# A change to a kernel

A Trainium2 kernel in raw Bass. Each change is traced through the code before it is run; then its result is given, and at the end why.

## The inputs

From the reference program:

~~~python
kernel_name = 'mk_recurrent_d1_jaxref_r4_88aa77'
~~~

The reference program's inputs, by name, type and shape:

~~~text
L0_attn_x_bld: float32 [4, 1024, 256]
L0_attn_Wq: float32 [256, 16, 64]
L0_attn_Wkv_down: float32 [256, 64]
L0_attn_Wk_up: float32 [64, 16, 64]
L0_attn_Wv_up: float32 [64, 16, 64]
L0_attn_Wout: float32 [16, 64, 256]
L0_ffn_wqkv: float32 [2, 256, 1536]
L0_ffn_q_scale: float32 [2, 64]
L0_ffn_k_scale: float32 [2, 64]
L0_ffn_wo: float32 [2, 512, 256]
L0_ffn_ln_g: float32 [2, 256]
L0_ffn_ln_b: float32 [2, 256]
L0_ffn_w1: float32 [2, 256, 1364]
L0_ffn_b1: float32 [2, 1364]
L0_ffn_w2: float32 [2, 682, 256]
L0_ffn_b2: float32 [2, 256]
~~~

## The kernel

This version passes the check below. Parts that the changes do not touch are left out, as marked.

~~~python
from contextlib import ExitStack
import numpy as np
import concourse.bass as bass
from concourse import mybir
F32 = mybir.dt.float32
F32R = mybir.dt.float32r
ALU = mybir.AluOpType
ACT = mybir.ActivationFunctionType
AX_X = mybir.AxisListType.X
P = 128
B, N, D = 4, 1024, 256
KD = D // P
NT = N // P
CH = 512
NC = N // CH
SB = 4
QN = SB * NC
TC = CH // P
DH = 64
LH = 8
LP = LH // 2
INNER = LH * DH
# ... lines 23 to 27 left out
GH = 16
GP = GH // 2
# ... lines 30 to 47 left out
def semaphores(nc, ctx, prefix, names):
    return {n: ctx.enter_context(nc.semaphore(prefix + n)) for n in names.split()}
def clear(nc, sems):
    with nc.Block() as block:
        @block.gpsimd
        def _(pool):
            for sem in sems.values():
                pool.sem_clear(sem)
def three(pe, out, pairs, start=True, stop=True):
    last, n = None, len(pairs)
    for i, (wh, wl, xh, xl) in enumerate(pairs):
        pe.matmul(out, wh, xh, start=start and i == 0, stop=False)
        pe.matmul(out, wh, xl, start=False, stop=False)
        last = pe.matmul(out, wl, xh, start=False, stop=stop and i == n - 1)
    return last
def setup(nc, ident, ones, eps, s):
    with nc.Block() as block:
        @block.gpsimd
        def _(pool):
            pool.memset(ident[:, :], 0.0).then_inc(s["const"], 1)
            pool.memset(ones[:, :], 1.0 / D).then_inc(s["const"], 1)
            pool.memset(eps[:, :], EPS).then_inc(s["const"], 1)
# ... lines 70 to 74 left out
def layernorm_tokens(dve, s, xtok, xn, bst, mv, dev, rstd):
    dve.wait_ge(s["x_in"], 16)
    for t in range(NT):
        dve.bn_stats(bst[:, t, :], xtok[:, t, :]).then_inc(s["stats"], 1)
    for t in range(NT):
        dve.wait_ge(s["stats"], t + 1)
        dve.bn_aggr(mv[:, t, :], bst[:, t, :]).then_inc(s["moments"], 1)
    dve.wait_ge(s["dev"], 1)
    dve.reciprocal(rstd[:, :], dev[:, :]).then_inc(s["rstd"], 1)
    dve.wait_ge(s["rstd"], 1)
    for t in range(NT):
        dve.tensor_scalar(xn[:, t, :], xtok[:, t, :], mv[:, t, 0:1], rstd[:, t:t + 1],
                          ALU.subtract, ALU.mult).then_inc(s["xn"], 1)
def deviations(act, s, mv, dev, eps):
    act.wait_ge(s["moments"], NT)
    act.activation(dev[:, :], mv[:, :, 1], ACT.Sqrt, bias=eps[:, :]).then_inc(s["dev"], 1)
def transpose_tokens(pe, s, xn, ps, ident):
    for kt in range(KD):
        for c in range(NC):
            for t in range(TC):
                g = c * TC + t
                pe.wait_ge(s["xn"], g + 1)
# ... lines 97 to 103 stand in the diff
        xtok = sb("n_xtok", [P, NT, D])
        xn = sb("n_xn", [P, NT, D])
        xT = sb("n_xT", [P, KD, N])
        bst = sb("n_bst", [P, NT, 6])
        mv = sb("n_mv", [P, NT, 2])
        dev = sb("n_dev", [P, NT])
        rstd = sb("n_rstd", [P, NT])
        with nc.Fori(0, B) as b:
            with nc.Block() as block:
                @block.sync
                def _(sp):
# ... lines 115 to 123 stand in the diff
                @block.tensor
                def _(pe):
                    transpose_tokens(pe, s, xn, ps, ident)
                @block.scalar
                def _(act):
                    deviations(act, s, mv, dev, eps)
                    for i in range(KD * NC):
                        act.wait_ge(s["xnT"], i + 1)
                        act.activation(xT[:, i // NC, (i % NC) * CH:(i % NC + 1) * CH], ps[:, i, :],
                                       ACT.Copy).then_inc(s["copied"], 1)
            clear(nc, s)
def stage_l(nc, A, state, ident, ones, eps, ps):
    (wqkv, q_scale, k_scale, wo, ln_g, ln_b, w1, b1, w2, b2, rot) = A
    with ExitStack() as ctx:
        sb = lambda n, sh, dt=F32: ctx.enter_context(nc.sbuf_tensor(n, sh, dt))
# ... lines 139 to 141 left out
        W2_hi, W2_lo = two("l_w2", [P, HT, D])
        Wo_hi, Wo_lo = two("l_wo", [P, LP, D])
# ... lines 144 to 169 left out
        SP = sb("l_sp", [P, 4, 2, 2 * P])
        mn = sb("l_mn", [P, 4, 2])
        ls = sb("l_ls", [P, 2, LH])
        rl = sb("l_rl", [P, 2, LH])
        PT = sb("l_pt", [P, 3, CH])
        rbs = sb("l_rbs", [P, 2, CH])
        ctxf = sb("l_ctxf", [P, 2, CH])
# ... lines 177 to 202 left out
        def layer_block(block, b):
# ... lines 204 to 206 left out
            BT = 3
# ... lines 208 to 210 left out
            BP = 3
            BC = 5
# ... lines 213 to 224 left out
            def copy_turned(eng, u):
                slots, _ = keys(u)
                k = len(slots) * P
                src = ps[:, BP + u % 2, :].rearrange("p (h k) -> p h k", h=2)[:, :, 0:k]
                dst = PT[:, u % 3, :].rearrange("p (h k) -> p h k", h=2)[:, :, 0:k]
# ... lines 230 to 234 left out
            def _(sp):
                def load(q):
                    c = q % NC
                    src = groups[bass.ds(b, 1), q // NC, :, :, max(c * CH - 1, 0):(c + 1) * CH]
# ... lines 239 to 250 left out
            def _(pe):
                def proj(g):
# ... lines 253 to 260 left out
                    for i in range(3):
                        cols = slice(i * INNER, (i + 1) * INNER)
                        tok = slice(t * P, (t + 1) * P)
# ... lines 264 to 282 left out
                def scores(u):
# ... lines 284 to 292 left out
                    slots, _ = keys(u)
# ... lines 294 to 303 left out
                def turn_p(u):
# ... lines 305 to 309 left out
                    slots, _ = keys(u)
# ... lines 311 to 316 left out
                def weigh(u):
# ... lines 318 to 324 left out
                    slots, _ = keys(u)
# ... lines 326 to 332 left out
                def spread(g):
                    pe.wait_ge(s["rl"], g + 1)
                    if g % TC:
                        pe.wait_ge(s["rbs"], g)
                    elif g:
                        pe.wait_ge(s["xout"], KD * (g // TC))
                    for j in range(LP):
                        for h in range(2):
                            last = pe.matmul(ps[64 * h:64 * h + 64, BR, j * P:(j + 1) * P],
                                             rl[:, g % 2, 2 * j + h:2 * j + h + 1].to_broadcast([P, DH]), ident[:, :],
                                             start=True, stop=True, skip_group_check=True)
                    last.then_inc(s["rb"], 1)
# ... lines 345 to 428 left out
            def _(act):
# ... lines 430 to 455 left out
                def exps(u):
                    j, g = u % LP, u // LP
                    slots, _ = keys(u)
                    n = P * len(slots)
                    if j == 0 and g >= 2:
                        act.wait_ge(s["rl"], g - 1)
                    for h in range(2):
                        act.wait_ge(s["ttr"], 2 * u + h + 1)
                        act.activation(SP[:, u % 4, h, 0:n], SP[:, u % 4, h, 0:n], ACT.Exp, bias=mn[:, u % 4, h:h + 1],
                                       scale=-1.0, accum_out=ls[:, g % 2, 2 * j + h:2 * j + h + 1]).then_inc(s["ex"], 1)
# ... lines 466 to 470 left out
                def copy_r(g):
                    act.wait_ge(s["rb"], g + 1)
                    if g >= 2:
                        act.wait_ge(s["ctx"], g - 1)
                    if g >= TC and g % TC < 2:
                        act.wait_ge(s["u"], HT * (g // TC))
                    act.activation(rbs[:, g % 2, :], ps[:, BR, :], ACT.Copy).then_inc(s["rbs"], 1)
# ... lines 478 to 518 left out
            def _(dve):
# ... lines 520 to 567 left out
                def masked(u):
                    j, g = u % LP, u // LP
                    slots, mk = keys(u)
                    n = P * len(slots)
                    dve.wait_ge(s["sc"], u + 1)
                    if u >= 4:
                        dve.wait_ge(s["tr"], u - 3)
                    if j == 0:
                        dve.wait_ge(s["nrn"], g + 1)
                    for h in range(2):
                        dve.tensor_tensor_reduce(SP[:, u % 4, h, 0:n], ps[:, BS + u % 3, h * n:(h + 1) * n], mk,
                                                 nrn[:, g % NT, 2 * j + h:2 * j + h + 1], BIG, ALU.add, ALU.min,
                                                 mn[:, u % 4, h:h + 1]).then_inc(s["ttr"], 1)
# ... lines 581 to 585 left out
                def recip(g):
                    dve.wait_ge(s["ex"], 2 * LP * (g + 1))
                    if g >= 2:
                        dve.wait_ge(s["rb"], g - 1)
                    dve.reciprocal(rl[:, g % 2, :], ls[:, g % 2, :]).then_inc(s["rl"], 1)
                def normalise(g):
                    q, t = g // TC, g % TC
                    dve.wait_ge(s["pv"], LP * (g + 1))
                    dve.wait_ge(s["rbs"], g + 1)
                    if g >= 2:
                        dve.wait_ge(s["clo"], g - 1)
                    if q and t == 0:
                        dve.wait_ge(s["w2"], KD * q)
                    dve.tensor_tensor(ctxf[:, g % 2, :], ps[:, BC + g % 2, :], rbs[:, g % 2, :], ALU.mult).then_inc(s["ctx"], 1)
                    dve.wait_ge(s["ctx"], g + 1)
                    dve.tensor_copy(ah[:, 0:LP, t * P:(t + 1) * P], ctxf[:, g % 2, :].rearrange("p (j k) -> p j k", j=LP)
                                    ).then_inc(s["chi"], 1)
                def residual(q):
                    for k in range(KD):
                        dve.wait_ge(s["wo"], KD * q + k + 1)
                        row = xw[:, q % NC, k, 1:CH + 1]
                        dve.tensor_tensor(row, ps[:, BO + k, :], row, ALU.add).then_inc(s["xw"], 1)
                    dve.wait_ge(s["xw"], KD * (q + 1))
                    if q % NC < NC - 1:
                        dve.tensor_copy(xw[:, q % NC + 1, 1, 0:1], xw[:, q % NC, 1, CH:CH + 1]).then_inc(s["xcol"], 1)
# ... lines 611 to 685 left out
            def _(pool):
                for q in range(-1, QN):
                    if q >= 0:
                        for t in range(TC):
                            g = q * TC + t
                            pool.wait_ge(s["chi"], g + 1)
                            cols = slice(t * P, (t + 1) * P)
# ... lines 693 to 709 left out
        with nc.Fori(0, DEPTH) as l:
            one = lambda t: t[bass.ds(l, 1)]
            with nc.Block() as block:
                @block.sync
                def _(sp):
# ... lines 715 to 736 left out
                def _(pool):
# ... lines 738 to 745 left out
                    for i in range(2):
                        for h in range(2):
# ... lines 748 to 751 left out
                            pool.tensor_tensor(rotS[:, i, :, h * H2:(h + 1) * H2], st_r[:, :, 3 * i + 1 + h, :],
                                               other, ALU.mult).then_inc(w["tab"], 1)
# ... lines 754 to 760 left out
                    pool.wait_ge(w["masked"], 3)
                @block.tensor
                def _(pe):
# ... lines 764 to 772 left out
                def _(dve):
# ... lines 774 to 776 left out
                    dve.tensor_tensor(b1c[0:HW, :, 0:HT - 1], b1c[0:HW, :, 0:HT - 1], bias[0:HW, :, 0:HT - 1], ALU.add
                                      ).then_inc(w["biased"], 1)
                    dve.tensor_tensor(b1c[0:HREM, :, HT - 1], b1c[0:HREM, :, HT - 1], bias[0:HREM, :, HT - 1],
                                      ALU.add).then_inc(w["biased"], 1)
                    for k in range(KD):
                        dve.tensor_scalar(st_1[k], st_1[k], lg[:, k:k + 1], None, ALU.mult).then_inc(w["scaled"], 1)
# ... lines 783 to 786 left out
                    parts += [(W2_hi[0:HW, 0:HT - 1, :], W2_lo[0:HW, 0:HT - 1, :], st_2[0:HW, 0:HT - 1, :])]
                    parts += [(W2_hi[0:HREM, HT - 1, :], W2_lo[0:HREM, HT - 1, :], st_2[0:HREM, HT - 1, :])]
                    dve.wait_ge(w["scaled"], KD)
                    for hi, lo, src in parts:
                        dve.tensor_copy(hi, src).then_inc(w["hi"], 1)
                        n_hi += 1
                        dve.wait_ge(w["hi"], n_hi)
                        dve.tensor_tensor(lo, src, hi, ALU.subtract).then_inc(w["lo"], 1)
                    dve.wait_ge(w["lo"], len(parts))
                    dve.wait_ge(w["biased"], 2)
            clear(nc, w)
            with nc.Fori(0, B // SB) as b:
# ... lines 799 to 805 stand in the diff
        two = lambda n, sh: (sb(n + "_hi", sh, F32R), sb(n + "_lo", sh, F32R))
        Gh, Gl = two("g_wq", [P, KD, GH * DH])
        Oh, Ol = two("g_wo", [P, GP, D])
# ... lines 809 to 815 stand in the diff
        latf = sb("g_latf", [DH, N])
        latV = sb("g_latV", [P, NT, DH])
        qst = sb("g_q", [P, GH, CH], F32R)
        SP = sb("g_sp", [P, 2, 4, N])
        PT = sb("g_pt", [P, 4, CH])
        rbs = sb("g_rbs", [P, 2, 2 * P])
# ... lines 822 to 836 stand in the diff
        HD_ = GH * DH
        wq_s = sflat[:, 0:KD * HD_].rearrange("p (k n) -> p k n", k=KD)
        wk_s = sflat[0:DH, 2048:2048 + HD_]
        wv_s = sflat[0:DH, 3072:3072 + HD_]
        wo_s = sflat[:, 4096:4096 + GP * D].rearrange("p (j n) -> p j n", j=GP)
        wqT = sflat[:, 6144:6144 + GP * D].rearrange("p (j n) -> p j n", j=GP)
        wkT = xflat[:, 0:GP * DH].rearrange("p (j n) -> p j n", j=GP)
        wvT = xflat[:, 512:512 + GP * DH].rearrange("p (j n) -> p j n", j=GP)
        kd_s = xflat[:, 1024:1024 + KD * DH].rearrange("p (k n) -> p k n", k=KD)
        with nc.Block() as block:
            @block.sync
            def _(sp):
                for dst, src in ((wq_s, Wq.rearrange("(k p) h d -> p k (h d)", p=P)),
                                 (wk_s, Wk_up.rearrange("c h d -> c (h d)")),
                                 (wv_s, Wv_up.rearrange("c h d -> c (h d)")),
                                 (wo_s, Wout.rearrange("h d o -> (h d) o").rearrange("(j p) o -> p j o", p=P)),
                                 (kd_s, Wkv_down.rearrange("(k p) c -> p k c", p=P))):
                    sp.dma_start(dst, src).then_inc(w["load"], 16)
            @block.gpsimd
            def _(pool):
# ... lines 857 to 862 left out
            def _(pe):
# ... lines 864 to 874 left out
                pe.wait_ge(w["copied"], 6)
# ... lines 876 to 890 left out
            def _(dve):
                dve.wait_ge(w["load"], 16 * 5)
                for i in range(2):
                    dve.tensor_copy(Kh[:, :, i * DH:(i + 1) * DH], kd_s).then_inc(w["khi"], 1)
                dve.wait_ge(w["khi"], 2)
                for i in range(2):
                    dve.tensor_tensor(Kl[:, :, i * DH:(i + 1) * DH], kd_s, Kh[:, :, i * DH:(i + 1) * DH],
                                      ALU.subtract).then_inc(w["klo"], 1)
                dve.wait_ge(w["tq"], 1)
                for i in range(4):
                    dve.tensor_copy(wqT[:, 2 * i:2 * i + 2, :], ps[:, i, :].rearrange("p (j n) -> p j n", j=2)
                                    ).then_inc(w["copied"], 1)
                for i, dst in enumerate((wkT, wvT)):
                    dve.wait_ge(w["tk"], i + 1)
                    dve.tensor_copy(dst, ps[:, 4 + i, :].rearrange("p (j n) -> p j n", j=GP)).then_inc(w["copied"], 1)
                for k in range(KD):
                    for a in range(2):
                        i = 2 * k + a
                        dve.wait_ge(w["g"], i + 1)
                        view = lambda t: t[:, k, :].rearrange("p (j a n) -> p j a n", j=GP, a=2)[:, :, a, :]
                        src = ps[:, i, :].rearrange("p (j n) -> p j n", j=GP)
                        dve.tensor_scalar(view(Gh), src, DH ** -0.5, None, ALU.mult).then_inc(w["ghi"], 1)
                        dve.wait_ge(w["ghi"], i + 1)
                        dve.scalar_tensor_tensor(out=view(Gl), in0=src, scalar=DH ** -0.5, in1=view(Gh),
                                                 op0=ALU.mult, op1=ALU.subtract).then_inc(w["glo"], 1)
                for a in range(2):
                    dve.wait_ge(w["o"], a + 1)
                    rows = slice(64 * a, 64 * a + 64)
                    for i in range(4):
                        src = ps[rows, 4 * a + i, :].rearrange("p (j n) -> p j n", j=2)
                        dve.tensor_copy(Oh[rows, 2 * i:2 * i + 2, :], src).then_inc(w["hi"], 1)
                        dve.wait_ge(w["hi"], 4 * a + i + 1)
                        dve.tensor_tensor(Ol[rows, 2 * i:2 * i + 2, :], src, Oh[rows, 2 * i:2 * i + 2, :],
                                          ALU.subtract).then_inc(w["lo"], 1)
                dve.wait_ge(w["lo"], 8)
                dve.wait_ge(w["klo"], 2)
# ... lines 927 to 946 stand in the diff
                                     xtok[:, c * TC:(c + 1) * TC, :]).then_inc(s["out"], 16)
# ... lines 948 to 984 stand in the diff
                    def turn(u, k):
                        n = first[u] + k
                        if k == 0:
# ... lines 988 to 1062 stand in the diff
                        if h == 0 and u >= 2:
                            act.wait_ge(s["rl"], u - 1)
                        act.activation(SP[:, u % 2, h, 0:n], SP[:, u % 2, h, 0:n], ACT.Exp, bias=mn[:, u % 2, h:h + 1],
                                       scale=-1.0, accum_out=ls[:, u % 2, h:h + 1]).then_inc(s["ex"], 1)
                    def copy(u, k):
                        n = first[u] + k
                        if n % 2:
# ... lines 1070 to 1131 stand in the diff
                        if u >= 2:
# ... lines 1133 to 1185 stand in the diff
        ones = ctx.enter_context(nc.sbuf_tensor("ones", [P, P], F32))
# ... lines 1187 to 1195 stand in the diff
def kernel(**inputs):
    import numpy as _np
    import concourse.bacc as _bacc
    from concourse import mybir as _mybir
    from concourse.bass_utils import run_bass_kernel_spmd as _run
    nc = _bacc.Bacc("TRN2", target_bir_lowering=False, num_devices=1)
    arrays, args = {}, []
    for name in _INS:
        a = _np.ascontiguousarray(inputs[name])
        arrays[f"in_{name}_dram"] = a
        args.append(nc.dram_tensor(f"in_{name}_dram", a.shape, _mybir.dt.from_np(a.dtype), kind="ExternalInput").ap())
    rot = rotary_tables()
    arrays["rotary_dram"] = rot
    args.append(nc.dram_tensor("rotary_dram", rot.shape, _mybir.dt.from_np(rot.dtype), kind="ExternalInput").ap())
    args.append(nc.dram_tensor("out_0_dram", (B, N, D), _mybir.dt.float32, kind="ExternalOutput").ap())
# ... lines 1211 to 1213 left out
~~~

## The check

Each version is built for the chip and then run in the instruction-level simulator with its race detector on. The run must end, and the outputs must be finite and agree with the reference within bounds. A version can fail by a data race, a semaphore race, a deadlock, NaN or inf, wrong values, a read of memory that it has not written, or a refusal by the build. The simulator fills memory that was never written with NaN and refuses most reads of bytes that still belong to an earlier tile.

## Change 1, to the kernel above

~~~diff
--- before.py
+++ after.py
@@ -97,7 +97,7 @@
                 last = pe.transpose(ps[:, kt * NC + c, t * P:(t + 1) * P], xn[:, g, kt * P:(kt + 1) * P],
                                     ident[:, :])
             last.then_inc(s["xnT"], 1)
-def stage_n(nc, x, state, ident, eps, ps):
+def stage_n(nc, x, xnorm, state, ident, eps, ps):
     with ExitStack() as ctx:
         sb = lambda n, sh, dt=F32: ctx.enter_context(nc.sbuf_tensor(n, sh, dt))
         s = semaphores(nc, ctx, "n_", "x_in stats moments dev rstd xn xnT copied out")
@@ -115,9 +115,10 @@
                     sp.dma_start(xtok[:, :, :], x[bass.ds(b, 1)].rearrange("b (t p) d -> p (b t) d", p=P)
                                  ).then_inc(s["x_in"], 16)
                     sp.wait_ge(s["copied"], KD * NC)
-                    sp.dma_start(state[bass.ds(b, 1)].rearrange("b p k n -> p (b k) n"), xT[:, :, :]
-                                 ).then_inc(s["out"], 16)
-                    sp.wait_ge(s["out"], 16)
+                    for dst in (xnorm, state):
+                        sp.dma_start(dst[bass.ds(b, 1)].rearrange("b p k n -> p (b k) n"), xT[:, :, :]
+                                     ).then_inc(s["out"], 16)
+                    sp.wait_ge(s["out"], 16 * 2)
                 @block.vector
                 def _(dve):
                     layernorm_tokens(dve, s, xtok, xn, bst, mv, dev, rstd)
@@ -799,7 +800,7 @@
                 with nc.Block() as block:
                     layer_block(block, b)
                 clear(nc, s)
-def stage_g(nc, x, A, state, out, ident, eps, ps):
+def stage_g(nc, x, A, xnorm, state, out, ident, ps):
     Wq, Wkv_down, Wk_up, Wv_up, Wout = A
     with ExitStack() as ctx:
         sb = lambda n, sh, dt=F32: ctx.enter_context(nc.sbuf_tensor(n, sh, dt))
@@ -809,7 +810,7 @@
         Kh, Kl = two("g_wk", [P, KD, 2 * DH])
         mask = sb("g_mask", [P, N])
         xtok = sb("g_xtok", [P, NT, D])
-        xn = sb("g_xn", [P, NT, D])
+        xn = sb("g_xn", [P, KD, N])
         xnh, xnl = two("g_xn2", [P, KD, N])
         fT = sb("g_fT", [P, KD, N])
         lath, latl = two("g_lat", [P, N])
@@ -822,15 +823,11 @@
         ctxf = sb("g_ctxf", [P, 2, 2 * P])
         ch, cl = two("g_ctx", [P, GP, CH])
         prod = sb("g_prod", [P, KD, CH])
-        bst = sb("g_bst", [P, NT, 6])
-        mv = sb("g_mv", [P, NT, 2])
-        dev = sb("g_dev", [P, NT])
-        rstd = sb("g_rstd", [P, NT])
         mn = sb("g_mn", [P, 2, 4])
         ls = sb("g_ls", [P, 2, 4])
         rl = sb("g_rl", [P, 2, 4])
         w = semaphores(nc, ctx, "gw_", "load mask tq tk g o hi lo copied khi klo ghi glo")
-        s = semaphores(nc, ctx, "g_", "x_in stats moments dev rstd xn xnT xhi xlo f_in silu lat lathi latf latlo "
+        s = semaphores(nc, ctx, "g_", "x_in xn_in0 xn_in1 xhi xlo f_in silu lat lathi latf latlo "
                  "vt v q qhi qlo sc ttr ex tr eva evd pv rl rb rbs ctx chi clo wo prod back y out")
         sflat = SP[:, :, :, :].rearrange("p a b c -> p (a b c)")
         xflat = xtok[:, :, :].rearrange("p a b -> p (a b)")
@@ -927,20 +924,56 @@
         clear(nc, w)
         UQ = GH // 4
         UC = TC * UQ
-        tiles_of = lambda u: u // UQ + 1
-        first = [sum(tiles_of(v) for v in range(u)) for u in range(NC * UC + 1)]
-        BT, BC = 4, 6
+        UU = NC * UC
+        tile_of = lambda u: u // UC * TC + u % TC
+        tiles_of = lambda u: tile_of(u) + 1
+        first = [sum(tiles_of(v) for v in range(u)) for u in range(UU + 1)]
+        BT, NB, BC = 4, 3, 7
         place = lambda h: (h % 2) * 2 + h // 2
-        evs = lambda n, par: (n - par + 1) // 2 if n > par else 0
         chunk = lambda c: slice(c * CH, (c + 1) * CH)
+        order = [("queries", 0, 0)]
+        for u in range(UU + 2):
+            new, before = u < UU, 1 <= u <= UU
+            if u > UC and u % UC == 2 and new:
+                order += [("wout", u // UC - 1, 0)]
+            if u > UC and u % UC == 3 and new:
+                order += [("back", u // UC - 1, 0)]
+            order += [("scores", u, 0)] * new
+            if u >= 2 and tiles_of(u - 2) >= 2:
+                order += [("weigh", u - 2, tiles_of(u - 2) - 2)]
+            order += [("scores", u, 1)] * new
+            if u >= 2:
+                order += [("weigh", u - 2, tiles_of(u - 2) - 1), ("finish", u - 2, 0)]
+            if before:
+                order += [("turn", u - 1, k) for k in range(min(2, tiles_of(u - 1)))]
+            order += [("scores", u, 2)] * new
+            if before:
+                order += [("spread", u - 1, 0)]
+            order += [("scores", u, 3)] * (new and not (before and tiles_of(u - 1) > 2))
+            if before:
+                for k in range(2, tiles_of(u - 1)):
+                    order += [("turn", u - 1, k)] + [("scores", u, 3)] * (new and k == 2) + [("weigh", u - 1, k - 2)]
+            if new and u % TC == TC - 1 and u + 1 < UU:
+                order += [("queries", u // TC + 1, 0)]
+        order += [("wout", NC - 1, 0), ("back", NC - 1, 0)]
+        done = {"scores": lambda u, h: ("ttr", 4 * u + h + 1), "queries": lambda n, _: ("qlo", 4 * (n + 1)),
+                "wout": lambda c, _: ("prod", KD * (c + 1)), "back": lambda c, _: ("y", 2 * (c + 1))}
+        ring = [step for step in order if step[0] in done]
+        pair = {step: 2 * (r % 2) for r, step in enumerate(ring)}
+        free = {step: done[ring[r - 2][0]](*ring[r - 2][1:]) for r, step in enumerate(ring) if r >= 2}
+        def copied(n):
+            return ("eva", n // 2 + 1) if n % 2 else ("evd", n // 2 + 1)
         with nc.Fori(0, B) as b:
             with nc.Block() as block:
                 @block.sync
                 def _(sp):
+                    for c in range(NC):
+                        sp.dma_start(xn[:, :, chunk(c)], xnorm[bass.ds(b, 1), :, :, chunk(c)].rearrange(
+                            "b p k n -> p (b k) n")).then_inc(s[f"xn_in{c}"], 16)
+                    sp.dma_start(fT[:, :, :], state[bass.ds(b, 1)].rearrange("b p k n -> p (b k) n")
+                                 ).then_inc(s["f_in"], 16)
                     sp.dma_start(xtok[:, :, :], x[bass.ds(b, 1)].rearrange("b (t p) d -> p (b t) d", p=P)
                                  ).then_inc(s["x_in"], 16)
-                    sp.dma_start(fT[:, :, :], state[bass.ds(b, 1)].rearrange("b p k n -> p (b k) n")
-                                 ).then_inc(s["f_in"], 16)
                     for c in range(NC):
                         sp.wait_ge(s["y"], 2 * (c + 1))
                         sp.dma_start(out[bass.ds(b, 1), chunk(c)].rearrange("b (t p) d -> p (b t) d", p=P),
@@ -948,37 +981,32 @@
                     sp.wait_ge(s["out"], 16 * NC)
                 @block.tensor
                 def _(pe):
-                    transpose_tokens(pe, s, xn, ps, ident)
-                    pe.wait_ge(s["xlo"], KD * NC)
                     for c in range(NC):
+                        pe.wait_ge(s["xlo"], KD * (c + 1))
                         three(pe, ps[:, 4 + c, :], [(Kh[:, k, :], Kl[:, k, :], xnh[:, k, chunk(c)],
                                                      xnl[:, k, chunk(c)]) for k in range(KD)]).then_inc(s["lat"], 1)
-                    pe.wait_ge(s["latf"], NC)
-                    for t in range(NT):
-                        last = pe.transpose(ps[:, 6, t * DH:(t + 1) * DH], latf[:, t * P:(t + 1) * P],
-                                            ident[0:DH, 0:DH])
-                    last.then_inc(s["vt"], 1)
-                    def queries(c, j):
-                        n = c * GP + j
-                        if j >= 4:
-                            pe.wait_ge(s["qlo"], 2 * (n - 3))
-                        elif c:
-                            pe.wait_ge(s["prod"], KD * c)
-                        three(pe, ps[:, j % 4, :], [(Gh[:, k, j * P:(j + 1) * P], Gl[:, k, j * P:(j + 1) * P],
-                                                     xnh[:, k, chunk(c)], xnl[:, k, chunk(c)])
-                                                    for k in range(KD)]).then_inc(s["q"], 1)
-                    def scores(u, h):
-                        t, n = u // UQ, P * tiles_of(u)
-                        i = 4 * u + h
-                        if u % UC == 0 and h == 0:
-                            pe.wait_ge(s["qlo"], GH * (u // UC + 1))
+                    def latents_by_token():
+                        pe.wait_ge(s["latf"], NC)
+                        for t in range(NT):
+                            last = pe.transpose(ps[:, 6, t * DH:(t + 1) * DH], latf[:, t * P:(t + 1) * P],
+                                                ident[0:DH, 0:DH])
+                        last.then_inc(s["vt"], 1)
+                    def queries(n, bank):
+                        c, group = n // UQ, n % UQ
+                        for i in range(2):
+                            j = 2 * group + i
+                            three(pe, ps[:, bank + i, :], [(Gh[:, k, j * P:(j + 1) * P], Gl[:, k, j * P:(j + 1) * P],
+                                                            xnh[:, k, chunk(c)], xnl[:, k, chunk(c)])
+                                                           for k in range(KD)]).then_inc(s["q"], 1)
+                    def scores(u, h, bank):
+                        n = P * tiles_of(u)
+                        if u % TC == 0 and h == 0:
+                            pe.wait_ge(s["qlo"], 4 * (u // TC + 1))
                             pe.wait_ge(s["latlo"], NC)
-                        if i % (4 * UC) >= 2:
-                            pe.wait_ge(s["ttr"], i - 1)
-                        head, tok = 4 * (u % UQ) + h, slice(t % TC * P, (t % TC + 1) * P)
+                        head, tok = 4 * (u // TC % UQ) + h, slice(u % TC * P, (u % TC + 1) * P)
                         for k in range(-(-n // CH)):
-                            cols = slice(k * CH, min(n, (k + 1) * CH))
-                            o = ps[:, 2 * (i % 2) + k, 0:cols.stop - cols.start]
+                            cols = slice(k * CH, max(min(n, (k + 1) * CH), k * CH + 2 * P))
+                            o = ps[:, bank + k, 0:cols.stop - cols.start]
                             pe.matmul(o, qst[:, head, tok], lath[:, cols], start=True, stop=False)
                             last = pe.matmul(o, qst[:, head, tok], latl[:, cols], start=False, stop=True)
                         last.then_inc(s["sc"], 1)
@@ -988,75 +1016,93 @@
                             pe.wait_ge(s["ex"], 4 * (u + 1))
                             if u == 0:
                                 pe.wait_ge(s["v"], 1)
-                        if n >= 2:
-                            pe.wait_ge(s["eva"] if n % 2 else s["evd"], n // 2)
-                        if k == 0 and u and u % UC == 0:
-                            pe.wait_ge(s["y"], 2 * (u // UC))
+                        if n >= NB:
+                            name, value = copied(n - NB)
+                            pe.wait_ge(s[name], value)
                         for h in range(4):
                             c0 = place(h) * P
-                            last = pe.transpose(ps[:, BT + n % 2, c0:c0 + P], SP[:, u % 2, h, k * P:(k + 1) * P],
+                            last = pe.transpose(ps[:, BT + n % NB, c0:c0 + P], SP[:, u % 2, h, k * P:(k + 1) * P],
                                                 ident[:, :])
                         last.then_inc(s["tr"], 1)
                     def weigh(u, k):
                         n = first[u] + k
-                        pe.wait_ge(s["eva"] if n % 2 else s["evd"], n // 2 + 1)
-                        if k == 0 and u >= 2:
-                            pe.wait_ge(s["ctx"], u - 1)
+                        name, value = copied(n)
+                        pe.wait_ge(s[name], value)
                         for a in range(2):
-                            last = pe.matmul(ps[64 * a:64 * a + 64, BC + u % 2, 0:2 * P], latV[:, k, :],
+                            last = pe.matmul(ps[64 * a:64 * a + 64, BC, 0:2 * P], latV[:, k, :],
                                              PT[:, n % 4, a * 2 * P:(a + 1) * 2 * P], start=(k == 0),
                                              stop=(k == tiles_of(u) - 1), skip_group_check=True)
                         last.then_inc(s["pv"], 1)
                     def spread(u):
                         pe.wait_ge(s["rl"], u + 1)
+                        if u:
+                            pe.wait_ge(s["ctx"], u)
                         for j in range(2):
                             for h in range(2):
-                                last = pe.matmul(ps[64 * h:64 * h + 64, BC + u % 2, (2 + j) * P:(3 + j) * P],
+                                last = pe.matmul(ps[64 * h:64 * h + 64, BC, (2 + j) * P:(3 + j) * P],
                                                  rl[:, u % 2, 2 * j + h:2 * j + h + 1].to_broadcast([P, DH]),
                                                  ident[:, :], start=True, stop=True, skip_group_check=True)
                         last.then_inc(s["rb"], 1)
-                    for c in range(NC):
-                        for j in range(GP):
-                            queries(c, j)
-                        for u in range(c * UC, (c + 1) * UC + 2):
-                            new, old = u < (c + 1) * UC, c * UC < u <= (c + 1) * UC
-                            nk = tiles_of(u - 1) if old else 0
-                            for i in range(max(4, nk + 1)):
-                                if new and i < 4:
-                                    scores(u, i)
-                                if i < nk:
-                                    turn(u - 1, i)
-                                if i == 1 and u >= c * UC + 2:
-                                    spread(u - 2)
-                                if 1 <= i <= nk:
-                                    weigh(u - 1, i - 1)
+                    def wout(c, bank):
                         pe.wait_ge(s["clo"], UC * (c + 1))
                         for m in range(KD):
                             f = slice(m * P, (m + 1) * P)
-                            three(pe, ps[:, m, :], [(Oh[:, j, f], Ol[:, j, f], ch[:, j, :], cl[:, j, :])
-                                                    for j in range(GP)]).then_inc(s["wo"], 1)
+                            three(pe, ps[:, bank + m, :], [(Oh[:, j, f], Ol[:, j, f], ch[:, j, :], cl[:, j, :])
+                                                           for j in range(GP)]).then_inc(s["wo"], 1)
+                    def back(c, bank):
                         pe.wait_ge(s["prod"], KD * (c + 1))
                         for t in range(TC):
                             for m in range(KD):
-                                last = pe.transpose(ps[:, BT + t // 2, (t % 2) * D + m * P:(t % 2) * D + (m + 1) * P],
+                                last = pe.transpose(ps[:, bank + t // 2, (t % 2) * D + m * P:(t % 2) * D + (m + 1) * P],
                                                     prod[:, m, t * P:(t + 1) * P], ident[:, :])
                             if t % 2:
                                 last.then_inc(s["back"], 1)
+                    for step in order:
+                        name, u, k = step
+                        if step in free:
+                            sem, value = free[step]
+                            pe.wait_ge(s[sem], value)
+                        if name == "queries":
+                            queries(u, pair[step])
+                            if u == 0:
+                                latents_by_token()
+                        elif name == "scores":
+                            scores(u, k, pair[step])
+                        elif name == "turn":
+                            turn(u, k)
+                        elif name == "weigh":
+                            weigh(u, k)
+                        elif name == "spread":
+                            spread(u)
+                        elif name == "wout":
+                            wout(u, pair[step])
+                        elif name == "back":
+                            back(u, pair[step])
                 @block.scalar
                 def _(act):
-                    deviations(act, s, mv, dev, eps)
+                    for c in range(NC):
+                        act.wait_ge(s[f"xn_in{c}"], 16)
+                        for k in range(KD):
+                            act.activation(xnh[:, k, chunk(c)], xn[:, k, chunk(c)], ACT.Copy).then_inc(s["xhi"], 1)
                     act.wait_ge(s["f_in"], 16)
                     act.activation(fT[:, :, :], fT[:, :, :], ACT.Silu).then_inc(s["silu"], 1)
-                    for i in range(KD * NC):
-                        act.wait_ge(s["xnT"], i + 1)
-                        act.activation(xnh[:, i // NC, chunk(i % NC)], ps[:, i, :], ACT.Copy).then_inc(s["xhi"], 1)
                     for c in range(NC):
                         act.wait_ge(s["lat"], c + 1)
                         act.activation(lath[:, chunk(c)], ps[:, 4 + c, :], ACT.Copy).then_inc(s["lathi"], 1)
                         act.activation(latf[:, chunk(c)], ps[0:DH, 4 + c, :], ACT.Copy).then_inc(s["latf"], 1)
-                    act.wait_ge(s["vt"], 1)
-                    act.activation(latV[:, :, :], ps[:, 6, :].rearrange("p (t n) -> p t n", t=NT), ACT.Copy
-                                   ).then_inc(s["v"], 1)
+                    def latents_by_token():
+                        act.wait_ge(s["vt"], 1)
+                        act.activation(latV[:, :, :], ps[:, 6, :].rearrange("p (t n) -> p t n", t=NT), ACT.Copy
+                                       ).then_inc(s["v"], 1)
+                    def queries(n, bank):
+                        for i in range(2):
+                            act.wait_ge(s["q"], 2 * n + i + 1)
+                            if n >= UQ:
+                                act.wait_ge(s["sc"], 4 * TC * (n - UQ + 1))
+                            for a in range(2):
+                                rows = slice(64 * a, 64 * a + 64)
+                                act.activation(qst[rows, 2 * (2 * (n % UQ) + i) + a, :], ps[rows, bank + i, :], ACT.Copy
+                                               ).then_inc(s["qhi"], 1)
                     def exps(u, h):
                         n = P * tiles_of(u)
                         act.wait_ge(s["ttr"], 4 * u + h + 1)
@@ -1070,62 +1116,63 @@
                             act.wait_ge(s["tr"], n + 1)
                             if n >= 4:
                                 act.wait_ge(s["pv"], n - 3)
-                            act.activation(PT[:, n % 4, :], ps[:, BT + n % 2, :], ACT.Copy).then_inc(s["eva"], 1)
+                            act.activation(PT[:, n % 4, :], ps[:, BT + n % NB, :], ACT.Copy).then_inc(s["eva"], 1)
                     def copy_r(u):
                         act.wait_ge(s["rb"], u + 1)
                         if u >= 2:
                             act.wait_ge(s["ctx"], u - 1)
-                        act.activation(rbs[:, u % 2, :], ps[:, BC + u % 2, 2 * P:4 * P], ACT.Copy).then_inc(s["rbs"], 1)
-                    for c in range(NC):
-                        for j in range(GP):
-                            n = c * GP + j
-                            act.wait_ge(s["q"], n + 1)
-                            if c and j == 0:
-                                act.wait_ge(s["sc"], 4 * UC * c)
-                            for a in range(2):
-                                rows = slice(64 * a, 64 * a + 64)
-                                act.activation(qst[rows, 2 * j + a, :], ps[rows, j % 4, :], ACT.Copy).then_inc(s["qhi"], 1)
-                        for u in range(c * UC, (c + 1) * UC + 2):
-                            new, old = u < (c + 1) * UC, c * UC < u <= (c + 1) * UC
-                            nk = tiles_of(u - 1) if old else 0
-                            for i in range(max(4, nk + 1)):
-                                if new and i < 4:
-                                    exps(u, i)
-                                if i < nk:
-                                    copy(u - 1, i)
-                                if i == 1 and u >= c * UC + 2:
-                                    copy_r(u - 2)
+                        act.activation(rbs[:, u % 2, :], ps[:, BC, 2 * P:4 * P], ACT.Copy).then_inc(s["rbs"], 1)
+                    for step in order:
+                        name, u, k = step
+                        if name == "queries":
+                            queries(u, pair[step])
+                            if u == 0:
+                                latents_by_token()
+                        elif name == "scores":
+                            exps(u, k)
+                        elif name == "turn":
+                            copy(u, k)
+                        elif name == "spread":
+                            copy_r(u)
                 @block.vector
                 def _(dve):
-                    layernorm_tokens(dve, s, xtok, xn, bst, mv, dev, rstd)
-                    for i in range(KD * NC):
-                        dve.wait_ge(s["xhi"], i + 1)
-                        dve.tensor_tensor(xnl[:, i // NC, chunk(i % NC)], ps[:, i, :], xnh[:, i // NC, chunk(i % NC)],
-                                          ALU.subtract).then_inc(s["xlo"], 1)
+                    for c in range(NC):
+                        for k in range(KD):
+                            dve.wait_ge(s["xhi"], KD * c + k + 1)
+                            dve.tensor_tensor(xnl[:, k, chunk(c)], xn[:, k, chunk(c)], xnh[:, k, chunk(c)],
+                                              ALU.subtract).then_inc(s["xlo"], 1)
                     for c in range(NC):
                         dve.wait_ge(s["latf"], c + 1)
                         dve.tensor_tensor(latl[:, chunk(c)], ps[:, 4 + c, :], lath[:, chunk(c)], ALU.subtract
                                           ).then_inc(s["latlo"], 1)
-                    def masked(u, h):
-                        n, i = P * tiles_of(u), 4 * u + h
-                        dve.wait_ge(s["sc"], i + 1)
+                    def queries(n, bank):
+                        for i in range(2):
+                            for a in range(2):
+                                here, there = slice(64 * a, 64 * a + 64), slice(64 - 64 * a, 128 - 64 * a)
+                                head = 2 * (2 * (n % UQ) + i) + a
+                                dve.wait_ge(s["qhi"], 4 * n + 2 * i + 2)
+                                dve.tensor_tensor(qst[there, head, :], ps[here, bank + i, :], qst[here, head, :],
+                                                  ALU.subtract).then_inc(s["qlo"], 1)
+                    def masked(u, h, bank):
+                        n = P * tiles_of(u)
+                        dve.wait_ge(s["sc"], 4 * u + h + 1)
                         if h == 0 and u >= 2:
                             dve.wait_ge(s["tr"], first[u - 1])
-                        src = ps[:, 2 * (i % 2):2 * (i % 2) + 2, :].rearrange("p a b -> p (a b)")[:, 0:n]
+                        src = ps[:, bank:bank + 2, :].rearrange("p a b -> p (a b)")[:, 0:n]
                         dve.tensor_tensor_reduce(SP[:, u % 2, h, 0:n], src, mask[:, N - n:N], -1.0, BIG, ALU.add,
                                                  ALU.min, mn[:, u % 2, h:h + 1]).then_inc(s["ttr"], 1)
+                    def recip(u):
+                        dve.wait_ge(s["ex"], 4 * (u + 1))
+                        if u >= 2:
+                            dve.wait_ge(s["rb"], u - 1)
+                        dve.reciprocal(rl[:, u % 2, :], ls[:, u % 2, :]).then_inc(s["rl"], 1)
                     def copy(u, k):
                         n = first[u] + k
                         if n % 2 == 0:
                             dve.wait_ge(s["tr"], n + 1)
                             if n >= 4:
                                 dve.wait_ge(s["pv"], n - 3)
-                            dve.tensor_copy(PT[:, n % 4, :], ps[:, BT + n % 2, :]).then_inc(s["evd"], 1)
-                    def recip(u):
-                        dve.wait_ge(s["ex"], 4 * (u + 1))
-                        if u >= 2:
-                            dve.wait_ge(s["rb"], u - 1)
-                        dve.reciprocal(rl[:, u % 2, :], ls[:, u % 2, :]).then_inc(s["rl"], 1)
+                            dve.tensor_copy(PT[:, n % 4, :], ps[:, BT + n % NB, :]).then_inc(s["evd"], 1)
                     def normalise(u):
                         dve.wait_ge(s["pv"], first[u + 1])
                         dve.wait_ge(s["rbs"], u + 1)
@@ -1133,53 +1180,53 @@
                             dve.wait_ge(s["clo"], u - 1)
                         if u and u % UC == 0:
                             dve.wait_ge(s["wo"], KD * (u // UC))
-                        dve.tensor_tensor(ctxf[:, u % 2, :], ps[:, BC + u % 2, 0:2 * P], rbs[:, u % 2, :], ALU.mult
+                        dve.tensor_tensor(ctxf[:, u % 2, :], ps[:, BC, 0:2 * P], rbs[:, u % 2, :], ALU.mult
                                           ).then_inc(s["ctx"], 1)
                         dve.wait_ge(s["ctx"], u + 1)
-                        j, t = 2 * (u % UQ), u // UQ % TC
+                        j, t = 2 * (u // TC % UQ), u % TC
                         dve.tensor_copy(ch[:, j:j + 2, t * P:(t + 1) * P],
                                         ctxf[:, u % 2, :].rearrange("p (j k) -> p j k", j=2)).then_inc(s["chi"], 1)
-                    for c in range(NC):
-                        for j in range(GP):
-                            n = c * GP + j
-                            for a in range(2):
-                                here, there = slice(64 * a, 64 * a + 64), slice(64 - 64 * a, 128 - 64 * a)
-                                dve.wait_ge(s["qhi"], 2 * n + 2)
-                                dve.tensor_tensor(qst[there, 2 * j + a, :], ps[here, j % 4, :], qst[here, 2 * j + a, :],
-                                                  ALU.subtract).then_inc(s["qlo"], 1)
-                        for u in range(c * UC, (c + 1) * UC + 2):
-                            new, old = u < (c + 1) * UC, c * UC < u <= (c + 1) * UC
-                            nk = tiles_of(u - 1) if old else 0
-                            for i in range(max(4, nk + 1)):
-                                if new and i < 4:
-                                    masked(u, i)
-                                if i == 0 and old:
-                                    recip(u - 1)
-                                if i < nk:
-                                    copy(u - 1, i)
-                                if i == 2 and u >= c * UC + 2:
-                                    normalise(u - 2)
+                    def gate(c, bank):
                         dve.wait_ge(s["silu"], 1)
                         for m in range(KD):
                             dve.wait_ge(s["wo"], KD * c + m + 1)
-                            dve.tensor_tensor(prod[:, m, :], ps[:, m, :], fT[:, m, chunk(c)], ALU.mult
+                            dve.tensor_tensor(prod[:, m, :], ps[:, bank + m, :], fT[:, m, chunk(c)], ALU.mult
                                               ).then_inc(s["prod"], 1)
+                    def residual(c, bank):
+                        dve.wait_ge(s["x_in"], 16)
                         for i in range(2):
                             dve.wait_ge(s["back"], 2 * c + i + 1)
                             rows = xtok[:, c * TC + 2 * i:c * TC + 2 * i + 2, :]
-                            dve.tensor_tensor(rows, ps[:, BT + i, :].rearrange("p (t d) -> p t d", t=2), rows, ALU.add
+                            dve.tensor_tensor(rows, ps[:, bank + i, :].rearrange("p (t d) -> p t d", t=2), rows, ALU.add
                                               ).then_inc(s["y"], 1)
+                    for step in order:
+                        name, u, k = step
+                        if name == "queries":
+                            queries(u, pair[step])
+                        elif name == "scores":
+                            masked(u, k, pair[step])
+                        elif name == "turn":
+                            if k == 0:
+                                recip(u)
+                            copy(u, k)
+                        elif name == "finish":
+                            normalise(u)
+                        elif name == "wout":
+                            gate(u, pair[step])
+                        elif name == "back":
+                            residual(u, pair[step])
                 @block.gpsimd
                 def _(pool):
-                    for u in range(NC * UC):
+                    for u in range(UU):
                         pool.wait_ge(s["chi"], u + 1)
-                        j, t = 2 * (u % UQ), u // UQ % TC
+                        j, t = 2 * (u // TC % UQ), u % TC
                         cols = slice(t * P, (t + 1) * P)
                         pool.tensor_tensor(cl[:, j:j + 2, cols], ctxf[:, u % 2, :].rearrange("p (j k) -> p j k", j=2),
                                            ch[:, j:j + 2, cols], ALU.subtract).then_inc(s["clo"], 1)
             clear(nc, s)
 def build(nc, x, Wq, Wkv_down, Wk_up, Wv_up, Wout, wqkv, q_scale, k_scale, wo, ln_g, ln_b, w1, b1, w2, b2,
           rot, out):
+    xnorm = nc.dram_tensor("xnorm", [B, P, KD, N], F32).ap()
     state = nc.dram_tensor("state", [B, P, KD, N], F32).ap()
     with ExitStack() as ctx:
         ident = ctx.enter_context(nc.sbuf_tensor("ident", [P, P], F32))
@@ -1187,9 +1234,9 @@
         eps = ctx.enter_context(nc.sbuf_tensor("eps", [P, 1], F32))
         ps = ctx.enter_context(nc.psum_tensor("ps", [P, 8, CH], F32))
         setup(nc, ident, ones, eps, semaphores(nc, ctx, "s_", "const"))
-        stage_n(nc, x, state, ident, eps, ps)
+        stage_n(nc, x, xnorm, state, ident, eps, ps)
         stage_l(nc, (wqkv, q_scale, k_scale, wo, ln_g, ln_b, w1, b1, w2, b2, rot), state, ident, ones, eps, ps)
-        stage_g(nc, x, (Wq, Wkv_down, Wk_up, Wv_up, Wout), state, out, ident, eps, ps)
+        stage_g(nc, x, (Wq, Wkv_down, Wk_up, Wv_up, Wout), xnorm, state, out, ident, ps)
 _INS = ["L0_attn_x_bld", "L0_attn_Wq", "L0_attn_Wkv_down", "L0_attn_Wk_up", "L0_attn_Wv_up", "L0_attn_Wout",
         "L0_ffn_wqkv", "L0_ffn_q_scale", "L0_ffn_k_scale", "L0_ffn_wo", "L0_ffn_ln_g", "L0_ffn_ln_b",
         "L0_ffn_w1", "L0_ffn_b1", "L0_ffn_w2", "L0_ffn_b2"]
~~~

### Trace

1. Hunks in order:
 - `stage_n` takes `xnorm`; SP now does two stores on `out` and waits for 32.
 - `stage_g` loses `eps`; `xn` becomes `[P, KD, N]`; bst, mv, dev and rstd go. The semaphores x_in..xnT shrink to `x_in xn_in0 xn_in1`.
 - New tables: `UU`, `tile_of`, `order`, `ring`, `pair`, `free`, `copied`. Transposes use banks 4-6 (`NB=3`) and context uses the single bank `BC=7`.
 - SP loads: two xn chunks, fT, xtok.
 - PE: no token transpose; queries, scores, wout and back share bank pairs 0-1 and 2-3; weigh and spread both use bank 7.
 - ACT and DVE walk the same `order`; Pool indices change.
 - `build` adds DRAM `xnorm`.

2. Does every byte of the new `xn` have a writer? Stage N writes `xnorm[b]` from xT and waits `out` for 16*2, the full sum of both DMAs, so a partial count cannot pass. In stage G each chunk has its own semaphore, and ACT waits `xn_in{c}` for 16. DVE waits `xhi` `KD*c+k+1`, an increment made after ACT's wait, so its own read of xn is ordered too. DVE `residual` waits `x_in`, and ACT waits `f_in` before Silu. The removed norm waits go with their buffers. Closed.

3. Constants: UQ=4, UC=16, UU=32. `tiles_of` gives 1,2,3,4 repeated for u=0..15 and 5,6,7,8 repeated for u=16..31. `first` starts 0,1,3,6,10. Unit u uses head group `u//4%4` and token tile `u%4`, and Pool and normalise use the same indices. queries(n) increments `qlo` four times, and scores at `u%4==0` wait `4*(u//4+1)`. Correct.

4. Is qst overwritten early? queries(4) comes after iteration u=15 and rewrites group 0; ACT waits `sc` for 4*4*1=16, all scores of u=0..3. queries(7) comes after u=27 and waits for 64, covering u=12..15. DVE writes the other half-rows after `qhi` `4n+2i+2`, which also puts both ACT reads of that bank ahead of DVE's. Closed.

5. Ring pairs: each user takes `2*(r%2)` and waits for the consumer of `ring[r-2]`. For scores that is `ttr`, for queries `qlo`, for wout `prod`, for back `y`; each is counted from step indices in order. scores(3,3) follows scores(3,2) and waits for scores(3,1), `ttr` 14. queries(0) reads into pair 0, scores(0,0) takes pair 2, and scores(0,1) waits `qlo` 4. Both scores widths stay legal: n=128 gives columns 0:256, and n=640 gives a second piece 512:768, inside lath and one bank. DVE reads only n columns of them. Closed.

6. Could the interleaving deadlock? In iteration 18, PE wout(0) waits `clo` 16; unit 15 is finished on DVE in iteration 17, and Pool then increments. DVE reaches gate(0) before finish(16), whose wait is `wo` 2. back(0) in iteration 19 waits `prod` 2. The last wout(1) waits `clo` 32, after finish(31) in iteration 33. exps(u) waits `rl` u-1, given by recip(u-2) in iteration u-1. masked(u) waits `tr` `first[u-1]`, all turns of u-2, already issued on PE. No cycle.

7. Transpose banks: turn n waits `copied(n-3)`: n=3 waits for `evd` 1 (n=0), and n=5 waits for `evd` 2 (n=2). PT slot n%4 is refilled after `pv` n-3, that is after weigh n-4. PE turns run at most two ahead of weigh inside a unit, so the slot wait can be met. Bank 6 held latent transposes; turn(0,0) waits `v`, and n=2 comes later. Banks 4 and 5 were read for latl, and scores wait `latlo` NC first. Closed.

8. Bank 7: do the two users interleave badly in accumulation? Unit 2 (three tiles) on PE: spread(2), turn(2,2), scores(3,3), weigh(2,0), then in iteration 4 weigh(2,1), weigh(2,2), and later spread(3). The `start=True` matmuls of spread never fall inside an open weigh group. Spread(3) waits `ctx` 3, so normalise(2) has read both halves' products. Sums are right and the bytes are disjoint: 0:256 for weigh, 256:512 for spread.

9. Who reads bank 7 meanwhile? ACT `copy_r(2)` waits `rb` 3 and then reads `ps[:, BC, 2 * P:4 * P]`. Is PE's weigh(2,0) held until that read is over? Its only wait is `copied(3)`, `eva` 2. ACT's program is exps(3,0), exps(3,1), copy of n=3, exps(3,2), copy_r(2), so `eva` 2 fires before copy_r(2). The removed line `pe.wait_ge(s["ctx"], u - 1)` gave no such order either, but then the bank alternated and spread came after all of its unit's weighing.

10. Do PE's steps between the two close it? turn(2,2), n=5, waits `evd` 2, a DVE copy of an earlier tile. scores(3,3) waits `ttr` 14 from masked(3,1), which DVE runs before recip(2). Nothing among these follows copy_r(2). `rbs` is waited on only by DVE normalise, and that reaches PE through `ctx` only at the next spread. So PE writing bank 7 and ACT reading bank 7, all four quadrants in both cases, are unordered. The same holds for every unit with three or more tiles; in units 16-31, weigh(u,0) follows just as closely. The Trainium skill's PSUM page says two engines on one bank and quadrant collide even at disjoint columns, and that guarding must be by bank. The old layout used another bank here: weigh(u-1) with spread(u-2), opposite parity.

11. Remaining places: normalise(u) waits `pv` and `rbs`, and the next PE write to bank 7, spread(u+1), waits `ctx` u+1, so DVE and PE are ordered. ACT's copy_r and DVE's read are ordered by `rbs`. Units with one or two tiles have weigh(u,0) an iteration later. SBUF in stage G shrinks slightly. `clear(nc, s)` covers the new names, since they are in the dict.

12. Weighing: data values, counts and progress all close. The one open place is bank 7, first at unit 2: PE weigh(2,0) against ACT copy_r(2), with no wait between them. The bytes are disjoint, so a byte-only detector would let it pass; a bank-level one reports it. The forecast is a PSUM bank conflict.

Verdict before the run: it fails with a data race (chance of passing: 36 in 100).

### Result

The version failed with a data race.

~~~text
PsumBankConflict: PSUM bank conflict (core 0): PE WRITE(ps) and the earlier Activation READ(ps) both use PSUM bank 7, partitions 0-31, and nothing orders them: the earlier instruction is Activation instruction #1258 and engine PE is only synchronized with Activation instructions through #1254.
Prior Instruction I-11404 : ACT Activation wait:S[g_rb]>=1 out=[dt.float32@g_rbs_set:[[512, 128], [1, 256]]] in=[dt.float32@ps_set+3840:[[4096, 128], [1, 256]], 0, 1, 0] func=ActivationFunctionType.Copy  update:S[g_rbs]++1
Current Instruction I-9297 :  PE Matmult wait:S[g_evd]>=1 out=[dt.float32@ps_set+3584:[[4096, 64], [1, 256]]] in=[dt.float32@g_pt_set:[[2048, 128], [1, 256]], dt.float32@g_latV_set:[[512, 128], [1, 64]]] start_tensor_calc=True stop_tensor_calc=True tile_size=(128, 64) tile_position=(0, 0) 
~~~

## Trying a fix

Steps 9 and 10 found this fault; step 11 wrongly cleared one-tile units. The PE matmul waiting `g_evd` 1, with start and stop both true, is `weigh(0, 0)`; the Activation waiting `g_rb` 1 is `copy_r(0)`. `weigh(u, 0)` always follows `spread(u)`, so it must wait `rbs` `u + 1`.

~~~diff
--- before.py
+++ after.py
@@ -1027,4 +1027,6 @@
                     def weigh(u, k):
                         n = first[u] + k
+                        if k == 0:
+                            pe.wait_ge(s["rbs"], u + 1)
                         name, value = copied(n)
                         pe.wait_ge(s[name], value)
~~~

Every `weigh(u, 0)` now starts after `copy_r(u)` has read bank 7, and the later tiles follow in PE order. The next spread keeps its wait on `ctx`. The risk is a cycle: `copy_r(u)` needs only `rb` `u + 1` and `ctx` `u - 1`, both produced by steps earlier in `order`, and the next `rbs` increment needs a later spread. Both close. A hidden fault in the later interleaving is the remaining risk. Chance of passing: 87 in 100.

The patched version passed the check.

The run confirms that the race detector now finds PE's first weighing write to bank 7 ordered after ACT's read, and that the added wait causes no deadlock; the patched version was not run on a chip. The patch cures the fault with one wait per unit. It gives up the overlap of `copy_r(u)` with `weigh(u, 0)` and with the PE steps queued behind it, and keeps the single context bank and the new order.

## Why change 1 failed

The deciding rule, in the message and the Trainium skill's PSUM page, goes by bank and quadrant: disjoint columns still collide. Before the change, neighbouring units used different banks, and `pe.wait_ge(s["ctx"], u - 1)` put the next unit in the same bank behind `normalise`, which waits for `rbs`. A chip would be harmed when the accesses overlap: error 1004, possibly wrong reads.

The trace in hindsight. Steps 9 and 10 decided it, and what they say of unit 2 holds; the run stopped at an earlier unit with the same fault.

Step 12, "first at unit 2", is false: the report is unit 0, with one tile. Step 11 set aside "Units with one or two tiles" because their weigh comes an iteration later; that orders nothing. With two tiles it is the same: unit 1's weigh(1,0) in iteration 3 waits for `eva` 1, while PE's latest `ex` wait is 8, ahead of copy_r(1).

The result settles step 12's doubt: for two engines' accesses to PSUM the detector goes by bank and quadrant, not by bytes alone. That the patched version passes fits steps 2 to 8, which found no second fault.

To carry over. When two PSUM results are merged into one bank and their producers reordered, check that each engine's read of either half is waited for before PE's next write to the same quadrants of that bank, for the first and shortest units too; an iteration of distance is not an order.
